# A change to a kernel

A Trainium2 kernel in raw Bass. Each change is traced through the code before it is run; then its result is given, and at the end why.

## The inputs

The reference program's inputs, by name, type and shape:

~~~text
x: float32 [4, 512, 512]
ctx_512: float32 [4, 512, 128]
L0_xattn_W0: float32 [8, 128, 64]
L0_xattn_a_self0: float32 [8, 64]
L0_xattn_a_neigh0: float32 [8, 64]
L0_xattn_b0: float32 [8, 64]
L0_xattn_W1: float32 [8, 512, 64]
L0_xattn_a_self1: float32 [8, 64]
L0_xattn_a_neigh1: float32 [8, 64]
L0_xattn_b1: float32 [8, 64]
L0_ffn_gate_w: float32 [8, 512]
L0_ffn_gate_proj: float32 [8, 352, 512]
L0_ffn_up_proj: float32 [8, 352, 512]
L0_ffn_down_proj: float32 [8, 512, 352]
L1_xattn_W_k: float32 [128, 128]
L1_xattn_b_k: float32 [128]
L1_xattn_ln_gamma: float32 [512]
L1_xattn_ln_beta: float32 [512]
L1_ffn_w_gate: float32 [512, 2048]
L1_ffn_w_up: float32 [512, 2048]
L1_ffn_w_down: float32 [2048, 512]
~~~

## The kernel

This version passes the check below. Parts that the changes do not touch are left out, as marked.

~~~python
from contextlib import ExitStack
from itertools import islice
import concourse.bass as bass
from concourse import mybir
F32 = mybir.dt.float32
F32R = mybir.dt.float32r
BF16 = mybir.dt.bfloat16
I32 = mybir.dt.int32
ALU = mybir.AluOpType
ACT = mybir.ActivationFunctionType
AX = mybir.AxisListType
P = 128
B, N, D = 4, 512, 512
T = B * N // P
TB = N // P
DC = D // P
CTX = 128
H, FO = 8, 64
E, FE = 8, 352
RE = -(-FE // P)
I = 2048
# ... lines 22 to 34 left out
def load_expert(sp, rt, dram, e, gate_up=True, down=True):
    at = slice(e, e + 1) if isinstance(e, int) else bass.ds(e, 1)
    for d in range(DC if gate_up else 0):
        sp.dma_start(rt["raw_gu"][:, d], dram["moe_gu"][at, :, d].rearrange("o p k f -> (o p) k f")
                     ).then_inc(rt["ld_gu"], 16)
    for r in range(RE if down else 0):
        sp.dma_start(rt["raw_dn"][:, r], dram["moe_dn"][at, :, r].rearrange("o p n -> (o p) n")
                     ).then_inc(rt["ld_dn"], 16)
class Chain:
    def __init__(self, eng, sem):
        self.eng, self.sem, self.n = eng, sem, 0
    def link(self, ins):
        self.n += 1
        ins.then_inc(self.sem, 1)
        self.eng.wait_ge(self.sem, self.n)
def product3(eng, out, lhs_hi, lhs_lo, rhs_hi, rhs_lo, start, stop):
    eng.matmul(out, lhs_hi, rhs_lo, start=start, stop=False)
# ... lines 52 to 58 stand in the diff
        self.mv = sb(tag + "mean_var", [P, T, 2], F32)
# ... lines 60 to 66 stand in the diff
        self.turned = sem(tag + "turned")
        self.hi_done = sem(tag + "hi_done")
        self.lo_done = sem(tag + "lo_done")
    def bank(self, t):
        return self.banks[self.order[t]]
    def dve_stats(self, chain, c):
        for i in range(TB):
            ins = chain.eng.bn_stats(self.stats[:, i, :], self.X[:, TB * c + i, :])
        chain.link(ins)
        for i in range(TB):
            ins = chain.eng.bn_aggr(self.mv[:, TB * c + i, :], self.stats[:, i, :])
        chain.link(ins)
        chain.eng.tensor_scalar(self.ve[:, TB * c:TB * c + TB], self.mv[:, TB * c:TB * c + TB, 1], EPS, None,
                                ALU.add).then_inc(self.var_ready, 1)
    def pool_rstd(self, eng, c):
        eng.wait_ge(self.var_ready, c + 1)
        s = slice(TB * c, TB * c + TB)
        eng.tensor_tensor(self.rstd[:, s], self.ve[:, s], self.negh[:, 0:TB], ALU.pow).then_inc(self.rstd_ready, 1)
# ... lines 85 to 94 left out
    def pool_rstd_for_act(self, eng, c):
        eng.wait_ge(self.var_ready, c + 1)
        s = slice(TB * c, TB * c + TB)
        eng.tensor_tensor(self.rstd[:, s], self.ve[:, s], self.negh[:, 0:TB], ALU.pow).then_inc(self.rstd_ready, 1)
        eng.wait_ge(self.rstd_ready, 2 * c + 1)
        eng.tensor_tensor(self.nmean[:, s], self.nmean[:, s], self.rstd[:, s], ALU.mult).then_inc(self.rstd_ready, 1)
    def act_norm(self, eng, t):
        if t % TB == 0:
            eng.wait_ge(self.rstd_ready, 2 * (t // TB) + 2)
        if t >= self.nb:
            eng.wait_ge(self.turned, t - self.nb + 1)
        eng.activation(self.xn[:, t % self.nb, :], self.X[:, t, :], ACT.Identity, bias=self.nmean[:, t:t + 1],
                       scale=self.rstd[:, t:t + 1]).then_inc(self.xn_ready, 1)
    def dve_norm(self, eng, t):
        if t % TB == 0:
            eng.wait_ge(self.rstd_ready, t // TB + 1)
        if t >= self.nb:
            eng.wait_ge(self.turned, t - self.nb + 1)
        eng.tensor_scalar(self.xn[:, t % self.nb, :], self.X[:, t, :], self.mv[:, t, 0:1], self.rstd[:, t:t + 1],
                          ALU.subtract, ALU.mult).then_inc(self.xn_ready, 1)
    def pe_turn(self, eng, t):
        bank = self.bank(t)
        eng.wait_ge(self.xn_ready, t + 1)
        before = [n for n in range(t) if self.order[n] == self.order[t]]
        if before:
            eng.wait_ge(self.lo_done, before[-1] + 1)
        for d in range(DC):
            ins = eng.transpose(bank[:, P * d:P * d + P], self.xn[:, t % self.nb, P * d:P * d + P], self.ident[:, :])
        ins.then_inc(self.turned, 1)
    def act_hi(self, eng, t, hi):
        eng.wait_ge(self.turned, t + 1)
        eng.copy(hi, self.bank(t).rearrange("p (d n) -> p d n", d=DC)).then_inc(self.hi_done, 1)
    def dve_lo(self, eng, t, hi, lo):
# ... lines 128 to 133 stand in the diff
        def sb(name, shape, dt=F32):
            return ctx.enter_context(nc.sbuf_tensor("g_" + name, shape, dt))
        sems = []
        def sem(name):
            sems.append(nc.alloc_semaphore(name="ga_" + name))
            return sems[-1]
        ps = outer["ps"]
        rows_dram, arg_dram = outer["gat_rows"], outer["gat_arg"]
        c_raw = sb("ctx_raw", [P, B, N])
        c_hi = sb("ctx_hi", [P, B, N], F32R)
        c_lo = sb("ctx_lo", [P, B, N], F32R)
        w_raw = sb("w_raw", [P, 1 + DC, D])
# ... lines 146 to 152 stand in the diff
        b1_lo = sb("b1_lo", [P, D], F32R)
# ... lines 154 to 170 left out
        wsum = sb("wsum", [P, 1 + DC, H])
# ... lines 172 to 178 left out
        per_part = sb("per_part", [P, 4])
# ... lines 180 to 185 stand in the diff
        first_made, first_ready = sem("first_made"), sem("first_ready")
# ... lines 187 to 194 stand in the diff
        arg2_got = [sem(f"arg2_got{b}") for b in range(B)]
        squared = sem("squared")
        h_done, h_exp, h_cut, h_made, h_hi_done, h_lo_done = (
# ... lines 198 to 204 stand in the diff
        with nc.Block() as block:
            @block.sync
            def _(sp):
                def load_ctx(b):
                    sp.dma_start(c_raw[:, b, :], dram["ctxT"][:, N * b:N * b + N]).then_inc(ld_c[b], 16)
# ... lines 210 to 220 left out
                for layer in range(2):
                    for j in range(2):
                        sp.dma_start(att[:, layer, j, :], dram[f"att{layer}"][j:j + 1, :].broadcast_to([P, D])
                                     ).then_inc(ld_att, 16)
# ... lines 225 to 230 stand in the diff
                    sp.dma_start(arg_dram[b].rearrange("(p i) o -> p (i o)", p=P), arg[:, TB * b:TB * b + TB]
                                 ).then_inc(arg_stored[b], 16)
                def store_rows(t):
                    sp.wait_ge(y_made, t + 1)
                    sp.dma_start(rows_dram[t // TB][P * (t % TB):P * (t % TB) + P, :], ybuf[:, t % 3, :]
                                 ).then_inc(y_stored[t % 3], 16)
                store_args(0)
                for t in range(T):
# ... lines 239 to 246 stand in the diff
                pool.wait_ge(first_made, 1)
                pool.memset(first_raw[0:1, :], 1.0).then_inc(first_made, 1)
                pool.memset(ident[:, :], 0.0).then_inc(pool_const, 1)
                pool.memset(negh[:, :], -0.5).then_inc(pool_const, 1)
                pool.wait_ge(pool_const, 2)
                pool.affine_select(out=ident[:, :], in_=ident[:, :], compare_op=ALU.not_equal, fill=1.0, base=0,
                                   pattern=[[-1, P]], channel_multiplier=1).then_inc(pool_const, 1)
                def second_arg(b):
                    pool.wait_ge(arg_stored[b], 16)
                    pool.wait_ge(place_made, 2 * b + 2)
                    for i in range(TB):
                        t = TB * b + i
# ... lines 259 to 300 stand in the diff
                    j = DC * b + fc
# ... lines 302 to 330 left out
                for b in range(B):
# ... lines 332 to 343 stand in the diff
                    act.wait_ge(ld_c[b], 16)
                    act.copy(c_hi[:, b, :], c_raw[:, b, :]).then_inc(c_hi_done, 1)
                def att_abs_of(layer):
                    act.activation(att[:, layer, :, :], att[:, layer, :, :], ACT.Abs).then_inc(att_abs, 1)
# ... lines 348 to 396 left out
                for t in range(T):
# ... lines 398 to 407 left out
                    if t in (1, 2):
# ... lines 409 to 415 stand in the diff
                link = chain.link
# ... lines 417 to 453 left out
                def row(t):
                    dve.wait_ge(f_cut, t + 1)
                    if t >= 3:
                        dve.wait_ge(y_stored[t % 3], 16 * (t // 3))
                    dve.scalar_tensor_tensor(out=ybuf[:, t % 3, :], in0=ubuf[:, t % 3, :], scalar=-1.0,
# ... lines 459 to 466 stand in the diff
                                      ALU.subtract).then_inc(w1_lo_done, 1)
                dve.wait_ge(w_hi_done, 1)
                dve.tensor_tensor(w_lo[:, 0, :], w_raw[:, 0, :], w_hi[:, 0, :].bitcast(F32),
                                  ALU.subtract).then_inc(w0_lo_done, 1)
# ... lines 471 to 496 left out
                for t in range(T):
# ... lines 498 to 510 left out
                    if t >= 1:
# ... lines 512 to 520 stand in the diff
                link(dve.tensor_reduce(emax[:, :], esum[:, :].rearrange("p (b f) -> p f b", b=B), AX.X, ALU.max))
                link(dve.tensor_scalar(ebits[:, :], emax[:, :].bitcast(I32), 23, None, ALU.arith_shift_right))
                link(dve.tensor_scalar(hcol[:, :], ebits[:, :], -126.0, LN2, ALU.add, ALU.mult))
                link(dve.tensor_scalar(emax[:, :], emax[:, :], EXP_SCALE, 1.0, ALU.mult, ALU.max))
# ... lines 525 to 527 left out
                link(dve.tensor_tensor(gap[:, :], top[:, :, 0], top[:, :, 1], ALU.subtract))
                link(dve.tensor_tensor(gap[:, :], gap[:, :], gap[:, :], ALU.mult))
                link(dve.tensor_scalar(gap[:, :], gap[:, :], (MASK / GAP_MIN) ** 2, None, ALU.mult))
                dve.wait_ge(squared, T)
# ... lines 532 to 539 stand in the diff
                link(dve.tensor_scalar(red[:, 3:5], red[:, 1:3], BOUND_MAX, None, ALU.is_le))
# ... lines 541 to 546 stand in the diff
    def __init__(self, eng, sem, per, turn):
        self.eng, self.sem, self.per, self.turn, self.n = eng, sem, per, turn, 0
    def link(self, ins):
        self.n += 1
        ins.then_inc(self.sem, 1)
        self.eng.wait_ge(self.sem, self.per * self.turn + self.n)
    def end(self):
        assert self.n == self.per, self.n
def gat_general(nc, outer, dram):
    X, ident, negh, ps = (outer[k] for k in ("X", "ident", "negh", "ps"))
    with ExitStack() as ctx:
        def sb(name, shape, dt=F32):
            return ctx.enter_context(nc.sbuf_tensor("gg_" + name, shape, dt))
        sems = []
        def sem(name):
            sems.append(nc.alloc_semaphore(name="gg_" + name))
            return sems[-1]
# ... lines 564 to 566 left out
        att = sb("att", [P, 2, 2, D])
# ... lines 568 to 607 left out
            def _(pool):
                pool.memset(pick_head[:, :, :], 0.0).then_inc(head_const, 1)
                pool.wait_ge(head_const, 1)
                pool.affine_select(out=pick_head[:, :, :], in_=pick_head[:, :, :], compare_op=ALU.not_equal, fill=1.0,
                                   base=0, pattern=[[-1, H], [0, P]], channel_multiplier=1).then_inc(head_const, 1)
                pool.wait_ge(var_ready, 1)
                for c in range(B):
                    s = slice(TB * c, TB * c + TB)
                    pool.tensor_tensor(rstd[:, s], rstd[:, s], negh[:, 0:TB], ALU.pow).then_inc(rstd_ready, 1)
# ... lines 617 to 746 left out
class Units:
    def __init__(self, tag, outer, U, R, slots, w_hi, w_lo, x_hi, x_lo, los):
        ps = outer["ps"]
        self.U, self.R, self.slots, self.los = U, R, slots, los
        self.w_hi, self.w_lo, self.x_hi, self.x_lo = w_hi, w_lo, x_hi, x_lo
        self.raw_gu, self.raw_dn, self.ld_gu, self.ld_dn = (outer[k] for k in ("raw_gu", "raw_dn", "ld_gu", "ld_dn"))
# ... lines 753 to 755 left out
        sem = outer["sem"]
# ... lines 757 to 836 left out
    def dve_hid(self, dve, u, c, r, sg, out):
        dve.wait_ge(self.silu, self.at(u, c, r) + 1)
        k = self.bank(c, r)
        dve.tensor_tensor(out, sg[:, k, :], self.UP[k], ALU.mult).then_inc(self.hid_made, 1)
# ... lines 841 to 859 stand in the diff
# ... lines 860 to 890 left out
# ... lines 891 to 913 stand in the diff
                pool.memset(before_p[:, :], 1.0).then_inc(const, 1)
                pool.memset(ones[:, :], 1.0).then_inc(const, 1)
                pool.iota(iota_i[:, :], [[1, P]], base=0, channel_multiplier=0).then_inc(const, 1)
                pool.iota(tok_i[:, :], [[P, T]], base=0, channel_multiplier=1).then_inc(const, 1)
                pool.wait_ge(const, 5)
                pool.affine_select(out=before_e[:, :, :], in_=before_e[:, :, :], compare_op=ALU.is_gt, fill=0.0, base=0,
# ... lines 920 to 951 stand in the diff
                pe.matmul(PRE[:, 0:T * E], before_p[:, :], k, start=True, stop=True)
                pe.matmul(TOT[:, 0:T * E], ones[:, :], k, start=True, stop=True).then_inc(counted, 1)
                pe.wait_ge(hot, 1)
                for j in range(J):
                    ins = pe.matmul(IDX[:, 0:2 * REAL], off_hot[:, j, :],
                                    blk_tok[:, j, :, :].rearrange("p w b -> p (w b)"), start=(j == 0),
                                    stop=(j == J - 1))
# ... lines 959 to 978 stand in the diff
            def _(dve):
                chain = Chain(dve, dve_chain)
# ... lines 981 to 1003 stand in the diff
                dve.tensor_tensor(gt[:, :, :, :], of_j, of_e, ALU.is_gt)
                link(dve.tensor_tensor(eq[:, :, :, :], of_j, of_e, ALU.is_equal))
                dve.tensor_tensor(lg[:, :, :], lg[:, :, :], per_e(lmax[:, :]), ALU.subtract).then_inc(shifted, 1)
                dve.wait_ge(const, 7)
# ... lines 1008 to 1090 left out
def moe(nc, outer, dram):
    X, ident, ps, sem, rt = (outer[k] for k in ("X", "ident", "ps", "sem", "route"))
    FP = RE * P
    kd = outer["kv"]
    with ExitStack() as ctx:
        def sb(name, shape, dt=F32):
            return ctx.enter_context(nc.sbuf_tensor("m_" + name, shape, dt))
# ... lines 1098 to 1119 left out
        gu_lo, dn_lo = sem("m_gu_lo"), sem("m_dn_lo")
        index_ready = sem("m_index_ready")
        gu_hi, dn_hi, ld_gu, ld_dn = rt["gu_hi"], rt["dn_hi"], rt["ld_gu"], rt["ld_dn"]
# ... lines 1123 to 1138 left out
        with nc.Block() as block:
            @block.sync
            def _(sp):
# ... lines 1142 to 1146 left out
                def body(g, j, i):
                    k = j % 2
                    sp.wait_ge(y_done, g + 2)
                    at = slice((g - 1) * P, g * P) if isinstance(g, int) else bass.ds((g - 1) * P, P)
                    sp.dma_start(rt["y_dram"][at, :], y[:, k, :]).then_inc(stored[k], 16)
# ... lines 1152 to 1158 stand in the diff
                for k in range(2):
                    sp.sem_inc(stored[k], 16)
# ... lines 1161 to 1165 left out
            def _(pool):
# ... lines 1167 to 1174 left out
                def split_down(e1, at):
                    pool.wait_ge(dn_hi, e1 + 1)
                    pool.tensor_tensor(rt["dn_w_lo"][:, at], rt["raw_dn"], rt["dn_w_hi"][:, at].bitcast(F32),
                                       ALU.subtract).then_inc(dn_lo, 1)
                def body(g, j, i):
                    if not isinstance(g, int):
                        pool.wait_ge(x_turned, g)
                        gather(g + 3, j % 4)
# ... lines 1183 to 1189 stand in the diff
                pipeline(pool, body)
# ... lines 1191 to 1194 left out
            def _(pe):
# ... lines 1196 to 1221 left out
                def body(g, j, i):
# ... lines 1223 to 1235 left out
                        turn_rows((j + 2) % 4, i + (j + 2) // 4 + 1)
# ... lines 1237 to 1242 stand in the diff
                pipeline(pe, body)
                turn_hidden(REAL - 1, 0)
                down(REAL - 1, 0, entries["last"])
            @block.scalar
            def _(act):
# ... lines 1248 to 1288 left out
            def _(dve):
# ... lines 1290 to 1304 left out
                        ins = dve.tensor_tensor(rt["gu_w_lo"][:, at, d], rt["raw_gu"][:, d].unsqueeze(1),
                                                rt["gu_w_hi"][:, at, d].bitcast(F32), ALU.subtract)
# ... lines 1307 to 1309 left out
                    dve.tensor_copy(rt["dn_w_hi"][:, at], rt["raw_dn"].unsqueeze(1)).then_inc(dn_hi, 1)
                def body(g, j, i):
# ... lines 1312 to 1317 left out
                    with dve.If((entry & NEXT) != 0):
                        split(number(entry), other(entry))
                        dve.wait_ge(down_done, g)
# ... lines 1321 to 1328 stand in the diff
                split_down(1, slice(1, 2))
# ... lines 1330 to 1335 left out
def image_attention(nc, outer, dram):
    X, ident, negh, ps, sem, rt = (outer[k] for k in ("X", "ident", "negh", "ps", "sem", "route"))
    with ExitStack() as ctx:
        def sb(name, shape, dt=F32):
            return ctx.enter_context(nc.sbuf_tensor("a_" + name, shape, dt))
        pair = [sb(f"pair{k}", [P, D]) for k in range(2 * TB)]
        x_hi = sb("x_hi", [P, 2, DC, N], F32R)
        x_lo = sb("x_lo", [P, 2, DC, N], F32R)
        kd = outer["kv"]
        c_raw, c_hi, c_lo, wk_hi, wk_lo, bk = (kd[k] for k in ("c_raw", "c_hi", "c_lo", "wk_hi", "wk_lo", "bk"))
# ... lines 1346 to 1363 left out
        norm = Norm("a_", sb, sem, X, ident, negh, [ps[:, 0, :], ps[:, 1, :]])
# ... lines 1365 to 1374 left out
        var_ready, rs_ready, y_ready, prob_ready, x_added = (
            sem("a_" + n) for n in ("svar_ready", "srs_ready", "y_ready", "prob_ready", "x_added"))
        dve_chain = sem("a_dve_chain")
# ... lines 1378 to 1381 left out
            def _(sp):
                sp.dma_start(gamma[:, :], dram["gamma"].broadcast_to([P, N])).then_inc(ld_row, 16)
                sp.dma_start(beta[:, :], dram["beta"].broadcast_to([P, N])).then_inc(ld_row, 16)
                sp.wait_ge(added, 4 * TB)
                for r in range(2):
                    sp.dma_start(outer["raw_gu"][:, r, :, :], dram["ffn_gu"][r]).then_inc(outer["ld_gu"][r], 16)
                for r in range(RQ):
                    sp.dma_start(outer["raw_dn"][:, r, :], dram["ffn_dn"][r]).then_inc(outer["ld_dn"][r], 16)
# ... lines 1390 to 1633 left out
    X, ident, negh, ps, sem = (outer[k] for k in ("X", "ident", "negh", "ps", "sem"))
    HN = N // 2
    with ExitStack() as ctx:
        def sb(name, shape, dt=F32):
            return ctx.enter_context(nc.sbuf_tensor("f_" + name, shape, dt))
# ... lines 1639 to 1652 left out
        norm = outer["ffn_norm"]
        tally = norm.xn[:, 0, :].bitcast(BF16).rearrange("p (r n) -> p r n", r=RQ)
        mag_ready, mag_free, masked, dve_chain = sem("f_mag_ready"), sem("f_mag_free"), sem("f_masked"), sem("f_dve_chain")
# ... lines 1656 to 1689 left out
            def _(pe):
                turns = iter(range(TB, T))
                def turn_two():
                    for t in islice(turns, 2):
                        norm.pe_turn(pe, t)
                turn_two()
                u.pe_gate_up(pe, 0, 0, tiles=range(1, RQ), first=True, between=turn_two)
                pe.wait_ge(norm.lo_done, T)
                u.pe_rest(pe)
# ... lines 1699 to 1817 left out
def build(nc, dram, out):
    with ExitStack() as ctx:
        def sem(name):
            return ctx.enter_context(nc.semaphore(name))
        def sb(name, shape, dt=F32):
            return ctx.enter_context(nc.sbuf_tensor(name, shape, dt))
        outer = {
            "sem": sem,
            "X": sb("x", [P, T, D]),
            "ident": sb("ident", [P, P]),
            "negh": sb("minus_half", [P, TB]),
            "flag": sb("flag", [1, 1], I32),
            "ps": ctx.enter_context(nc.psum_tensor("ps", [P, 8, 512], F32)),
            "ld_gu": [sem(f"ld_gate_up{r}") for r in range(2)],
            "ld_dn": [sem(f"ld_down{r}") for r in range(RQ)],
            "pool_const": sem("pool_const"),
# ... lines 1834 to 1838 left out
        route_ = outer["route"] = {
            "raw_gu": raw[:, 0:gu].rearrange("p (d k f) -> p d k f", d=DC, k=2),
            "raw_dn": raw[:, gu:gu + dn].rearrange("p (r n) -> p r n", r=RE),
            "slot": sb("slot", [P, 2 * T], I32),
# ... lines 1843 to 1848 stand in the diff
        }
        outer["gat_rows"] = [nc.dram_tensor(f"gat_rows{b}", (N, D), F32, kind="Internal").ap() for b in range(B)]
        outer["gat_arg"] = [nc.dram_tensor(f"gat_arg{b}", (N, 1), I32, kind="Internal").ap() for b in range(B)]
        gat_rows(nc, outer, dram)
# ... lines 1853 to 1858 stand in the diff
                                    ("wk_raw", [P, CTX], F32), ("wk_hi", [P, CTX], F32R), ("wk_lo", [P, CTX], F32R),
                                    ("bk", [P, 1], F32)):
                kv[name] = kv_inputs.enter_context(nc.sbuf_tensor("kv_" + name, shape, dt))
            for name, shape in (("gu_w", [P, 2, DC, 2, FE]), ("dn_w", [P, 2, RE, D])):
# ... lines 1863 to 1867 left out
            with ExitStack() as last:
                def sb_last(name, shape, dt=F32):
                    return last.enter_context(nc.sbuf_tensor(name, shape, dt))
                ps = outer["ps"]
# ... lines 1872 to 1879 left out
def kernel(x, ctx_512, L0_xattn_W0, L0_xattn_a_self0, L0_xattn_a_neigh0, L0_xattn_b0, L0_xattn_W1,
# ... lines 1881 to 1914 left out
    in_map, dram = {}, {}
    for name, v in arrays.items():
        in_map["in_" + name] = np.ascontiguousarray(v)
        dram[name] = nc.dram_tensor("in_" + name, v.shape, mybir.dt.from_np(v.dtype), kind="ExternalInput").ap()
# ... lines 1919 to 1922 left out
~~~

## The check

Each version is built for the chip and then run in the instruction-level simulator with its race detector on. The run must end, and the outputs must be finite and agree with the reference within bounds. A version can fail by a data race, a semaphore race, a deadlock, NaN or inf, wrong values, a read of memory that it has not written, or a refusal by the build. The simulator fills memory that was never written with NaN and refuses most reads of bytes that still belong to an earlier tile.

## Change 1, to the kernel above

~~~diff
--- before.py
+++ after.py
@@ -52,7 +52,7 @@
     eng.matmul(out, lhs_lo, rhs_hi, start=False, stop=False)
     return eng.matmul(out, lhs_hi, rhs_hi, start=False, stop=stop)
 class Norm:
-    def __init__(self, tag, sb, sem, X, ident, negh, banks, buffers=2, order=None):
+    def __init__(self, tag, sb, sem, X, ident, negh, banks, buffers=2, order=None, xn=None):
         self.order = order or [t % len(banks) for t in range(T)]
         self.X, self.ident, self.negh, self.banks, self.nb = X, ident, negh, banks, buffers
         self.stats = sb(tag + "stats", [P, TB, 6], F32)
@@ -60,7 +60,7 @@
         self.ve = sb(tag + "var_eps", [P, T], F32)
         self.rstd = sb(tag + "rstd", [P, T], F32)
         self.nmean = sb(tag + "minus_mean", [P, T], F32)
-        self.xn = sb(tag + "xn", [P, buffers, D], F32)
+        self.xn = sb(tag + "xn", [P, buffers, D], F32) if xn is None else xn
         self.var_ready = sem(tag + "var_ready")
         self.rstd_ready = sem(tag + "rstd_ready")
         self.xn_ready = sem(tag + "xn_ready")
@@ -128,6 +128,124 @@
         eng.wait_ge(self.hi_done, t + 1)
         eng.tensor_tensor(lo, self.bank(t).rearrange("p (d n) -> p d n", d=DC), hi.bitcast(F32),
                           ALU.subtract).then_inc(self.lo_done, 1)
+class Logits:
+    XN = 4
+    def __init__(self, sb, sem, outer, dram, x_hi, x_lo, turn_banks, LG, LT):
+        self.dram, self.rt = dram, outer["route"]
+        self.x_hi, self.x_lo, self.LG, self.LT, self.ident = x_hi, x_lo, LG, LT, outer["ident"]
+        self.norm = Norm("n_", sb, sem, outer["X"], outer["ident"], outer["negh"], turn_banks, self.XN)
+        self.gw_raw = sb("gw_raw", [P, DC, E], F32)
+        self.gw_hi = sb("gw_hi", [P, DC, E], F32R)
+        self.gw_lo = sb("gw_lo", [P, DC, E], F32R)
+        self.lgT = sb("lgT", [E, N], F32)
+        self.ld_gw, self.gw_hi_done, self.gw_lo_done = sem("ld_gw"), sem("gw_hi_done"), sem("gw_lo_done")
+        self.lg_done, self.lgT_done, self.lt_done, self.lg_made = (
+            sem(n) for n in ("lg_done", "lgT_done", "lt_done", "lg_made"))
+        self.xn_stored = [sem(f"xn_stored{k}") for k in range(self.XN)]
+    def sp_load(self, sp):
+        sp.dma_start(self.gw_raw[:, :, :], self.dram["gate_w"]).then_inc(self.ld_gw, 16)
+    def sp_store(self, sp, t):
+        k = t % self.XN
+        sp.wait_ge(self.norm.xn_ready, t + 1)
+        sp.dma_start(self.rt["xn_dram"][P * t:P * t + P, :], self.norm.xn[:, k, :]).then_inc(self.xn_stored[k], 16)
+    def sp_stored(self, sp):
+        for k in range(self.XN):
+            sp.wait_ge(self.xn_stored[k], 16 * T // self.XN)
+    def act_gate(self, act):
+        act.wait_ge(self.ld_gw, 16)
+        act.copy(self.gw_hi[:, :, :], self.gw_raw[:, :, :]).then_inc(self.gw_hi_done, 1)
+    def dve_gate(self, dve):
+        dve.wait_ge(self.gw_hi_done, 1)
+        dve.tensor_tensor(self.gw_lo[:, :, :], self.gw_raw[:, :, :], self.gw_hi[:, :, :].bitcast(F32),
+                          ALU.subtract).then_inc(self.gw_lo_done, 1)
+    def act_norm(self, act, t):
+        if t >= self.XN:
+            act.wait_ge(self.xn_stored[t % self.XN], 16 * (t // self.XN))
+        self.norm.act_norm(act, t)
+    def act_hi(self, act, t):
+        c, i = divmod(t, TB)
+        if i == 0 and c >= 1:
+            act.wait_ge(self.lg_done, c)
+        self.norm.act_hi(act, t, self.x_hi[:, :, P * i:P * i + P])
+    def dve_lo(self, dve, t):
+        s = slice(P * (t % TB), P * (t % TB) + P)
+        self.norm.dve_lo(dve, t, self.x_hi[:, :, s], self.x_lo[:, :, s])
+    def pe_logits(self, pe, c):
+        pe.wait_ge(self.norm.lo_done, TB * (c + 1))
+        if c == 0:
+            pe.wait_ge(self.gw_lo_done, 1)
+        if c >= 1:
+            pe.wait_ge(self.lgT_done, c)
+        for d in range(DC):
+            ins = product3(pe, self.LG[0:E, :], self.gw_hi[:, d, :], self.gw_lo[:, d, :], self.x_hi[:, d, :],
+                           self.x_lo[:, d, :], d == 0, d == DC - 1)
+        ins.then_inc(self.lg_done, 1)
+    def act_logits(self, act, c):
+        act.wait_ge(self.lg_done, c + 1)
+        if c >= 1:
+            act.wait_ge(self.lt_done, c)
+        act.copy(self.lgT[:, :], self.LG[0:E, :]).then_inc(self.lgT_done, 1)
+    def pe_turn_logits(self, pe, c):
+        pe.wait_ge(self.lgT_done, c + 1)
+        for i in range(TB):
+            t = TB * c + i
+            ins = pe.transpose(self.LT[:, E * t:E * t + E], self.lgT[:, P * i:P * i + P], self.ident[0:E, 0:E])
+        ins.then_inc(self.lt_done, 1)
+    def dve_logits(self, dve, c):
+        dve.wait_ge(self.lt_done, c + 1)
+        dve.tensor_copy(self.rt["lg"][:, TB * c:TB * c + TB, :],
+                        self.LT[:, E * TB * c:E * TB * (c + 1)].rearrange("p (t e) -> p t e", e=E)
+                        ).then_inc(self.lg_made, 1)
+def route_logits(nc, outer, dram):
+    with ExitStack() as ctx:
+        sems = []
+        def sb(name, shape, dt=F32):
+            return ctx.enter_context(nc.sbuf_tensor("rl_" + name, shape, dt))
+        def sem(name):
+            sems.append(nc.alloc_semaphore(name="rl_" + name))
+            return sems[-1]
+        ps = outer["ps"]
+        x_hi, x_lo = sb("x_hi", [P, DC, N], F32R), sb("x_lo", [P, DC, N], F32R)
+        lo = Logits(sb, sem, outer, dram, x_hi, x_lo, [ps[:, k, :] for k in range(4)], ps[:, 4, :], ps[:, 5, :])
+        norm, dve_chain = lo.norm, sem("dve_chain")
+        with nc.Block() as block:
+            @block.sync
+            def _(sp):
+                lo.sp_load(sp)
+                for t in range(T):
+                    lo.sp_store(sp, t)
+                lo.sp_stored(sp)
+            @block.gpsimd
+            def _(pool):
+                for c in range(B):
+                    norm.pool_rstd_for_act(pool, c)
+            @block.tensor
+            def _(pe):
+                for c in range(B):
+                    for i in range(TB):
+                        norm.pe_turn(pe, TB * c + i)
+                    lo.pe_logits(pe, c)
+                    lo.pe_turn_logits(pe, c)
+            @block.scalar
+            def _(act):
+                lo.act_gate(act)
+                for c in range(B):
+                    for i in range(TB):
+                        lo.act_norm(act, TB * c + i)
+                        lo.act_hi(act, TB * c + i)
+                    lo.act_logits(act, c)
+            @block.vector
+            def _(dve):
+                chain = Chain(dve, dve_chain)
+                lo.dve_gate(dve)
+                for c in range(B):
+                    norm.dve_stats_for_act(chain, c)
+                    for i in range(TB):
+                        lo.dve_lo(dve, TB * c + i)
+                    lo.dve_logits(dve, c)
+                dve.wait_ge(lo.lg_made, B)
+        nc.clear_and_free_semaphores(sems)
+        nc.all_engine_barrier()
 def gat_rows(nc, outer, dram):
     X, ident, negh, flag = outer["X"], outer["ident"], outer["negh"], outer["flag"]
     with ExitStack() as ctx:
@@ -146,7 +264,7 @@
         w_hi = sb("w_hi", [P, 1 + DC, D], F32R)
         w_lo = sb("w_lo", [P, 1 + DC, D], F32R)
         att = sb("att", [P, 2, 2, D])
-        scaled_w = sb("scaled_w", [P, 2, D])
+        scaled_w = sb("scaled_w", [P, 1 + DC, D])
         b0_col = sb("b0_col", [P, DC])
         b1_row = sb("b1_row", [P, D])
         b1_hi = sb("b1_hi", [P, D], F32R)
@@ -180,6 +298,8 @@
         red = sb("red", [1, 8])
         HBANK = [ps[:, k, :] for k in range(4)]
         FBANK = [ps[:, 4 + k, :] for k in range(4)]
+        lo = Logits(sb, sem, outer, dram, c_hi[:, :, :], c_lo[:, :, :], HBANK[0:3], HBANK[3], FBANK[0])
+        norm = lo.norm
         ld_x = [sem(f"ld_x{b}") for b in range(B)]
         ld_c = [sem(f"ld_c{b}") for b in range(B)]
         ld_w0, ld_w1, ld_b0, ld_b1, ld_att = (sem("ld_" + n) for n in ("w0", "w1", "b0", "b1", "att"))
@@ -187,8 +307,7 @@
         w_hi_done, w0_lo_done, w1_lo_done = sem("w_hi_done"), sem("w0_lo_done"), sem("w1_lo_done")
         c_hi_done, c_lo_done = sem("c_hi_done"), sem("c_lo_done")
         b1_hi_done, b1_lo_done = sem("b1_hi_done"), sem("b1_lo_done")
-        att_abs, att_sum, scaled_ready, scaled_free = (
-            sem(n) for n in ("att_abs", "att_sum", "scaled_ready", "scaled_free"))
+        att_abs, att_sum, scaled_ready = sem("att_abs"), sem("att_sum"), sem("scaled_ready")
         top_done, idx_done, arg_made, place_made = (
             sem(n) for n in ("top_done", "idx_done", "arg_made", "place_made"))
         arg_stored = [sem(f"arg_stored{b}") for b in range(B)]
@@ -198,7 +317,7 @@
             sem(n) for n in ("h_done", "h_exp", "h_cut", "h_made", "h_hi_done", "h_lo_done"))
         f_done, f_exp, f_cut, y_made = sem("f_done"), sem("f_exp"), sem("f_cut"), sem("y_made")
         y_stored = [sem(f"y_stored{k}") for k in range(3)]
-        rows_ready, x_added = sem("rows_ready"), sem("x_added")
+        x_added = [sem(f"x_added{b}") for b in range(B)]
         dve_chain = sem("dve_chain")
         bounds_ready, bounds_turned = sem("bounds_ready"), sem("bounds_turned")
         pool_const = outer["pool_const"]
@@ -225,6 +344,7 @@
                 load_x(2)
                 load_ctx(3)
                 load_x(3)
+                lo.sp_load(sp)
                 load_expert(sp, outer["route"], dram, 0)
                 def store_args(b):
                     sp.wait_ge(arg_made, b + 1)
@@ -239,8 +359,14 @@
                     store_rows(t)
                     if t % TB == 0 and t // TB + 1 < B:
                         store_args(t // TB + 1)
+                    if t == T - 2:
+                        for i in range(TB):
+                            lo.sp_store(sp, i)
+                for t in range(TB, T):
+                    lo.sp_store(sp, t)
                 for k in range(3):
                     sp.wait_ge(y_stored[k], 16 * len(range(k, T, 3)))
+                lo.sp_stored(sp)
             @block.gpsimd
             def _(pool):
                 pool.memset(first_raw[:, :], 0.0).then_inc(first_made, 1)
@@ -259,42 +385,40 @@
                         pool.indirect_dma_start(out=arg2[:, t:t + 1], out_offset=None, in_=arg_dram[b],
                                                 in_offset=bass.IndirectOffsetOnAxis(ap=place[:, t:t + 1], axis=0)
                                                 ).then_inc(arg2_got[b], 16)
-                def scale_w(k):
-                    layer = min(k, 1)
-                    if k < 2:
-                        pool.wait_ge(att_abs, layer + 1)
-                        pool.tensor_tensor(att[:, layer, 0, :], att[:, layer, 0, :], att[:, layer, 1, :],
-                                           ALU.add).then_inc(att_sum, 1)
-                        pool.wait_ge(att_sum, layer + 1)
-                    if k >= 2:
-                        pool.wait_ge(scaled_free, k - 1)
-                    pool.tensor_tensor(scaled_w[:, k % 2, :], w_raw[:, k, :], att[:, layer, 0, :],
-                                       ALU.mult).then_inc(scaled_ready, 1)
+                def scale_w(layer):
+                    pool.wait_ge(att_abs, layer + 1)
+                    pool.tensor_tensor(att[:, layer, 0, :], att[:, layer, 0, :], att[:, layer, 1, :],
+                                       ALU.add).then_inc(att_sum, 1)
+                    pool.wait_ge(att_sum, layer + 1)
+                    for k in ((0,), range(1, 1 + DC))[layer]:
+                        pool.tensor_tensor(scaled_w[:, k, :], w_raw[:, k, :], att[:, layer, 0, :],
+                                           ALU.mult).then_inc(scaled_ready, 1)
                 def add_rows(b):
-                    pool.wait_ge(rows_ready, b + 1)
+                    for k in range(3):
+                        pool.wait_ge(y_stored[k], 16 * len(range(k, TB * b + TB, 3)))
                     pool.wait_ge(arg2_got[b], 16 * TB)
                     pool.wait_ge(squared, TB * b + TB)
                     for i in range(TB):
                         t = TB * b + i
                         pool.indirect_dma_start(out=X[:, t, :], out_offset=None, in_=rows_dram[b],
                                                 in_offset=bass.IndirectOffsetOnAxis(ap=arg2[:, t:t + 1], axis=0),
-                                                compute_op=ALU.add).then_inc(x_added, 16)
-                def rows_of(b):
-                    for k in range(3):
-                        pool.wait_ge(y_stored[k], 16 * len(range(k, TB * b + TB, 3)))
-                    pool.sem_inc(rows_ready, 1)
+                                                compute_op=ALU.add).then_inc(x_added[b], 16)
                 second_arg(0)
-                for k in range(1 + DC):
-                    scale_w(k)
                 second_arg(1)
-                rows_of(0)
                 add_rows(0)
                 second_arg(2)
+                add_rows(1)
                 second_arg(3)
-                for b in range(1, B):
-                    rows_of(b)
-                    add_rows(b)
-                pool.wait_ge(x_added, 16 * T)
+                scale_w(0)
+                norm.pool_rstd_for_act(pool, 0)
+                add_rows(2)
+                scale_w(1)
+                norm.pool_rstd_for_act(pool, 1)
+                add_rows(3)
+                norm.pool_rstd_for_act(pool, 2)
+                norm.pool_rstd_for_act(pool, 3)
+                for b in range(B):
+                    pool.wait_ge(x_added[b], 16 * TB)
             @block.tensor
             def _(pe):
                 def hidden(b, fc):
@@ -332,12 +456,26 @@
                     for m in range(TB):
                         if b + 1 < B:
                             hidden(b + 1, m)
+                        if b == B - 1 and m == 2:
+                            pe.wait_ge(pool_const, 3)
+                            for i in range(3):
+                                norm.pe_turn(pe, i)
+                        if b == B - 1 and m == 3:
+                            norm.pe_turn(pe, 3)
                         features(b, m)
-                pe.wait_ge(pool_const, 3)
-                pe.wait_ge(bounds_ready, 1)
-                for j in range(3):
-                    ins = pe.transpose(HBANK[0][0:1, P * j:P * j + P], per_part[:, j:j + 1], ident[:, :])
-                ins.then_inc(bounds_turned, 1)
+                pe.wait_ge(y_made, T)
+                lo.pe_logits(pe, 0)
+                lo.pe_turn_logits(pe, 0)
+                for c in range(1, B):
+                    for i in range(TB):
+                        norm.pe_turn(pe, TB * c + i)
+                    lo.pe_logits(pe, c)
+                    lo.pe_turn_logits(pe, c)
+                    if c == 1:
+                        pe.wait_ge(bounds_ready, 1)
+                        for j in range(3):
+                            ins = pe.transpose(FBANK[1][0:1, P * j:P * j + P], per_part[:, j:j + 1], ident[:, :])
+                        ins.then_inc(bounds_turned, 1)
             @block.scalar
             def _(act):
                 def ctx_hi(b):
@@ -409,7 +547,27 @@
                         if t == 1:
                             act.wait_ge(ld_att, 64)
                         att_abs_of(t - 1)
+                    if t == 3:
+                        lo.act_gate(act)
+                    if t == 13:
+                        for i in range(TB):
+                            lo.act_norm(act, i)
+                    if t == 14:
+                        act.wait_ge(h_done, T)
+                        for i in range(3):
+                            lo.act_hi(act, i)
+                lo.act_hi(act, 3)
                 row_cut(T - 1)
+                for i in range(TB):
+                    lo.act_norm(act, TB + i)
+                lo.act_logits(act, 0)
+                for c in range(1, B):
+                    for i in range(TB):
+                        lo.act_hi(act, TB * c + i)
+                    lo.act_logits(act, c)
+                    if c + 1 < B:
+                        for i in range(TB):
+                            lo.act_norm(act, TB * (c + 1) + i)
             @block.vector
             def _(dve):
                 chain = Chain(dve, dve_chain)
@@ -459,8 +617,11 @@
                                              in1=FBANK[t % 4], op0=ALU.mult, op1=ALU.max).then_inc(y_made, 1)
                 def weight_sums(k):
                     dve.wait_ge(scaled_ready, k + 1)
-                    dve.tensor_reduce(wsum[:, k, :], scaled_w[:, k % 2, :].rearrange("p (h o) -> p h o", h=H), AX.X,
-                                      ALU.add, apply_absolute_value=True).then_inc(scaled_free, 1)
+                    return dve.tensor_reduce(wsum[:, k, :], scaled_w[:, k, :].rearrange("p (h o) -> p h o", h=H), AX.X,
+                                             ALU.add, apply_absolute_value=True)
+                def stats(c):
+                    dve.wait_ge(x_added[c], 16 * TB)
+                    norm.dve_stats_for_act(chain, c)
                 def w1_lo(d):
                     dve.wait_ge(w_hi_done, d + 2)
                     dve.tensor_tensor(w_lo[:, 1 + d, :], w_raw[:, 1 + d, :], w_hi[:, 1 + d, :].bitcast(F32),
@@ -512,9 +673,21 @@
                         row(t - 1)
                     if j < T:
                         hidden_lo(j)
-                    if 4 <= t < 5 + DC:
-                        weight_sums(t - 4)
+                    if t == 3:
+                        lo.dve_gate(dve)
+                    if t == 12:
+                        stats(0)
+                    if t == 14:
+                        stats(1)
+                        for i in range(3):
+                            lo.dve_lo(dve, i)
+                lo.dve_lo(dve, 3)
                 row(T - 1)
+                for i in range(TB):
+                    lo.dve_lo(dve, TB + i)
+                for k in range(DC):
+                    weight_sums(k)
+                link(weight_sums(DC))
                 link(dve.tensor_reduce(wmax[:, :], wsum[:, :, :], AX.X, ALU.max))
                 link(dve.tensor_reduce(cmax[:, :], c_raw[:, :, :], AX.XY, ALU.max, apply_absolute_value=True))
                 link(dve.tensor_tensor(per_part[:, 1:2], cmax[:, :], wmax[:, 0:1], ALU.mult))
@@ -532,8 +705,15 @@
                 link(dve.tensor_scalar(msq[:, :], msq[:, :], 1.0 / N, EPS, ALU.mult, ALU.add))
                 link(dve.tensor_tensor(gap[:, :], gap[:, :], msq[:, :], ALU.is_ge))
                 dve.tensor_reduce(per_part[:, 0:1], gap[:, :], AX.X, ALU.min).then_inc(bounds_ready, 1)
+                stats(2)
+                lo.dve_logits(dve, 0)
+                lo.dve_logits(dve, 1)
+                for i in range(TB):
+                    lo.dve_lo(dve, 2 * TB + i)
+                lo.dve_logits(dve, 2)
+                stats(3)
                 dve.wait_ge(bounds_turned, 1)
-                turned = HBANK[0]
+                turned = FBANK[1]
                 dve.tensor_reduce(red[:, 0:1], turned[0:1, 0:P], AX.X, ALU.min)
                 dve.tensor_reduce(red[:, 1:2], turned[0:1, P:2 * P], AX.X, ALU.add)
                 link(dve.tensor_reduce(red[:, 2:3], turned[0:1, 2 * P:3 * P], AX.X, ALU.add))
@@ -541,6 +721,10 @@
                 link(dve.tensor_tensor(red[:, 3:4], red[:, 3:4], red[:, 4:5], ALU.mult))
                 link(dve.tensor_tensor(red[:, 3:4], red[:, 3:4], red[:, 0:1], ALU.mult))
                 dve.tensor_copy(flag[:, :], red[:, 3:4])
+                for i in range(TB):
+                    lo.dve_lo(dve, 3 * TB + i)
+                lo.dve_logits(dve, 3)
+                dve.wait_ge(lo.lg_made, B)
         nc.clear_and_free_semaphores(sems)
         nc.all_engine_barrier()
 class LoopChain:
@@ -841,19 +1025,12 @@
     def dve_wait_acc(self, dve, u, c, i):
         dve.wait_ge(self.acc_done, 16 * u + (4 * c + i + 1))
 def route(nc, outer, dram):
-    X, ident, negh, ps, sem, rt = (outer[k] for k in ("X", "ident", "negh", "ps", "sem", "route"))
+    ps, sem, rt = (outer[k] for k in ("ps", "sem", "route"))
     J = 2 * T
-    XN = 4
     with ExitStack() as ctx:
         def sb(name, shape, dt=F32):
             return ctx.enter_context(nc.sbuf_tensor("r_" + name, shape, dt))
-        x_hi = sb("x_hi", [P, DC, N], F32R)
-        x_lo = sb("x_lo", [P, DC, N], F32R)
-        gw_raw = sb("gw_raw", [P, DC, E])
-        gw_hi = sb("gw_hi", [P, DC, E], F32R)
-        gw_lo = sb("gw_lo", [P, DC, E], F32R)
-        lgT = outer["kv"]["c_raw"][0:E, :]
-        lg = sb("lg", [P, T, E])
+        lg = rt["lg"]
         lmax = sb("lmax", [P, T])
         ex = sb("ex", [P, T, E])
         gt = sb("gt", [P, T, E, E])
@@ -891,23 +1068,11 @@
         tok_sum = sb("tok_sum", [P, REAL])
         tabf = sb("tabf", [1, 3, REAL])
         tcmp = sb("tcmp", [1, REAL, E])
-        norm = Norm("r_", sb, sem, X, ident, negh, [ps[:, k, :] for k in (0, 1, 6, 7)], XN)
-        LG, LT, PRE, TOT, IDX = ps[:, 2, :], ps[:, 3, :], ps[:, 4, :], ps[:, 5, :], ps[:, 6, :]
-        ld_gw, gw_hi_done, gw_lo_done, const = sem("r_ld_gw"), sem("r_gw_hi_done"), sem("r_gw_lo_done"), sem("r_const")
-        lg_done, lgT_done, lt_done, shifted, exped = (
-            sem("r_" + n) for n in ("lg_done", "lgT_done", "lt_done", "shifted", "exped"))
+        PRE, TOT, IDX = ps[:, 4, :], ps[:, 5, :], ps[:, 6, :]
+        const, shifted, exped = sem("r_const"), sem("r_shifted"), sem("r_exped")
         kept, counted, hot, idx_done, dve_chain = (
             sem("r_" + n) for n in ("kept", "counted", "hot", "idx_done", "dve_chain"))
-        xn_stored = [sem(f"r_xn_stored{k}") for k in range(XN)]
         with nc.Block() as block:
-            @block.sync
-            def _(sp):
-                sp.dma_start(gw_raw[:, :, :], dram["gate_w"]).then_inc(ld_gw, 16)
-                for t in range(T):
-                    sp.wait_ge(norm.xn_ready, t + 1)
-                    sp.dma_start(rt["xn_dram"][P * t:P * t + P, :], norm.xn[:, t % XN, :]).then_inc(xn_stored[t % XN], 16)
-                for k in range(XN):
-                    sp.wait_ge(xn_stored[k], 16 * T // XN)
             @block.gpsimd
             def _(pool):
                 pool.memset(before_e[:, :, :], 1.0).then_inc(const, 1)
@@ -920,32 +1085,8 @@
                                    pattern=[[1, E], [-1, E]], channel_multiplier=0).then_inc(const, 1)
                 pool.affine_select(out=before_p[:, :], in_=before_p[:, :], compare_op=ALU.is_gt, fill=0.0, base=0,
                                    pattern=[[1, P]], channel_multiplier=-1).then_inc(const, 1)
-                for c in range(B):
-                    norm.pool_rstd(pool, c)
-                pool.wait_ge(rt["gu_hi"], DC)
-                pool.tensor_tensor(rt["gu_w_lo"][:, 0], rt["raw_gu"], rt["gu_w_hi"][:, 0].bitcast(F32),
-                                   ALU.subtract)
-                pool.wait_ge(rt["dn_hi"], 1)
-                pool.tensor_tensor(rt["dn_w_lo"][:, 0], rt["raw_dn"], rt["dn_w_hi"][:, 0].bitcast(F32),
-                                   ALU.subtract)
             @block.tensor
             def _(pe):
-                for c in range(B):
-                    for i in range(TB):
-                        norm.pe_turn(pe, TB * c + i)
-                    pe.wait_ge(norm.lo_done, TB * (c + 1))
-                    if c == 0:
-                        pe.wait_ge(gw_lo_done, 1)
-                    if c >= 1:
-                        pe.wait_ge(lgT_done, c)
-                    for d in range(DC):
-                        ins = product3(pe, LG[0:E, :], gw_hi[:, d, :], gw_lo[:, d, :], x_hi[:, d, :], x_lo[:, d, :],
-                                       d == 0, d == DC - 1)
-                    ins.then_inc(lg_done, 1)
-                pe.wait_ge(lgT_done, B)
-                for t in range(T):
-                    ins = pe.transpose(LT[:, E * t:E * t + E], lgT[:, P * t:P * t + P], ident[0:E, 0:E])
-                ins.then_inc(lt_done, 1)
                 pe.wait_ge(const, 7)
                 pe.wait_ge(kept, 1)
                 k = keep[:, :, :].rearrange("p t e -> p (t e)")
@@ -959,20 +1100,10 @@
                 ins.then_inc(idx_done, 1)
             @block.scalar
             def _(act):
-                act.wait_ge(ld_gw, 16)
-                act.copy(gw_hi[:, :, :], gw_raw[:, :, :]).then_inc(gw_hi_done, 1)
-                for c in range(B):
-                    for i in range(TB):
-                        if i == 0 and c >= 1:
-                            act.wait_ge(lg_done, c)
-                        norm.act_hi(act, TB * c + i, x_hi[:, :, P * i:P * i + P])
-                    act.wait_ge(lg_done, c + 1)
-                    act.copy(lgT[:, N * c:N * c + N], LG[0:E, :]).then_inc(lgT_done, 1)
-                    if c == B - 1:
-                        act.wait_ge(rt["ld_gu"], 16 * DC)
-                        act.copy(rt["gu_w_hi"][:, 0], rt["raw_gu"]).then_inc(rt["gu_hi"], DC)
-                        act.wait_ge(rt["ld_dn"], 16 * RE)
-                        act.copy(rt["dn_w_hi"][:, 0], rt["raw_dn"]).then_inc(rt["dn_hi"], 1)
+                act.wait_ge(rt["ld_gu"], 16 * DC)
+                act.copy(rt["gu_w_hi"][:, 0], rt["raw_gu"]).then_inc(rt["gu_hi"], DC)
+                act.wait_ge(rt["ld_dn"], 16 * RE)
+                act.copy(rt["dn_w_hi"][:, 0], rt["raw_dn"]).then_inc(rt["dn_hi"], 1)
                 act.wait_ge(shifted, 1)
                 act.activation(ex[:, :, :], lg[:, :, :], ACT.Exp).then_inc(exped, 1)
             @block.vector
@@ -981,23 +1112,6 @@
                 link = chain.link
                 def per_e(a, shape=(P, T, E)):
                     return a.unsqueeze(2).broadcast_to(list(shape))
-                norm.dve_stats(chain, 0)
-                dve.wait_ge(gw_hi_done, 1)
-                dve.tensor_tensor(gw_lo[:, :, :], gw_raw[:, :, :], gw_hi[:, :, :].bitcast(F32),
-                                  ALU.subtract).then_inc(gw_lo_done, 1)
-                for c in range(B):
-                    if c + 1 < B:
-                        norm.dve_stats(chain, c + 1)
-                    for i in range(TB + 2):
-                        t = TB * c + i
-                        if i < TB:
-                            if t >= XN:
-                                dve.wait_ge(xn_stored[t % XN], 16 * (t // XN))
-                            norm.dve_norm(dve, t)
-                        if i >= 2:
-                            norm.dve_lo(dve, t - 2, x_hi[:, :, P * (i - 2):P * (i - 1)], x_lo[:, :, P * (i - 2):P * (i - 1)])
-                dve.wait_ge(lt_done, 1)
-                link(dve.tensor_copy(lg[:, :, :], LT[:, 0:T * E].rearrange("p (t e) -> p t e", e=E)))
                 link(dve.tensor_reduce(lmax[:, :], lg[:, :, :], AX.X, ALU.max))
                 of_e = lg[:, :, :].unsqueeze(3).broadcast_to([P, T, E, E])
                 of_j = lg[:, :, :].unsqueeze(2).broadcast_to([P, T, E, E])
@@ -1152,7 +1266,10 @@
                     entry = table(sp, g)
                     with sp.If((entry & MORE) != 0):
                         reload((entry & (NEXT - 1)).with_bounds(min_val=1, max_val=E - 2))
-                load_expert(sp, rt, dram, 1)
+                sp.wait_ge(gu_lo, 1)
+                load_expert(sp, rt, dram, 1, down=False)
+                sp.wait_ge(dn_lo, 1)
+                load_expert(sp, rt, dram, 1, gate_up=False)
                 sp.dma_start(kd["wk_raw"][:, :], dram["wkT"]).then_inc(kd["loaded"], 16)
                 sp.dma_start(kd["bk"][:, :], dram["bk"]).then_inc(kd["loaded"], 16)
                 sp.dma_start(kd["c_raw"][:, :], dram["ctxT"]).then_inc(kd["loaded"], 16)
@@ -1183,7 +1300,6 @@
                     entry = table(pool, g)
                     with pool.If((entry & NEXT) != 0):
                         split_down(number(entry), other(entry))
-                pool.sem_inc(dn_lo, 1)
                 for g in range(4):
                     gather(g, g)
                 split_down(1, slice(1, 2))
@@ -1237,6 +1353,7 @@
                     down(g - 1, 1 - k, last)
                 turn_rows(0, 1)
                 pe.wait_ge(x_lo_done, 1)
+                pe.wait_ge(gu_lo, 1)
                 product(GATE, 0, slice(0, 1), 0).then_inc(gate_done, 1)
                 product(UP, 0, slice(0, 1), 1).then_inc(up_done, 1)
                 turn_rows(1, 1)
@@ -1321,8 +1438,13 @@
                         split_down(number(entry), other(entry))
                 dve.memset(hid[:, :, :], 0.0).then_inc(hid_made, 2)
                 dve.wait_ge(hid_made, 2)
-                dve.sem_inc(gu_lo, 1)
+                dve.wait_ge(gu_hi, DC)
+                dve.tensor_tensor(rt["gu_w_lo"][:, 0], rt["raw_gu"], rt["gu_w_hi"][:, 0].bitcast(F32),
+                                  ALU.subtract).then_inc(gu_lo, 1)
                 rows_lo(0, 0)
+                dve.wait_ge(dn_hi, 1)
+                dve.tensor_tensor(rt["dn_w_lo"][:, 0], rt["raw_dn"], rt["dn_w_hi"][:, 0].bitcast(F32),
+                                  ALU.subtract).then_inc(dn_lo, 1)
                 hidden(0, 0)
                 rows_lo(1, 1)
                 split(1, slice(1, 2))
@@ -1843,6 +1965,7 @@
             "weight": sb("weight", [P, T, 2]),
             "token": sb("token", [P, REAL + 1], I32),
             "table": sb("table", [1, REAL], I32),
+            "lg": sb("logits", [P, T, E]),
             "xn_dram": nc.dram_tensor("xn_scratch", (B * N, D), F32, kind="Internal").ap(),
             "y_dram": nc.dram_tensor("y_scratch", (REAL * P, D), F32, kind="Internal").ap(),
             **{k: sem("e_" + k) for k in ("ld_gu", "ld_dn", "gu_hi", "dn_hi")},
@@ -1853,6 +1976,7 @@
         holds = nc.values_load(outer["flag"][0:1, 0:1], min_val=0, max_val=1)
         with nc.If(holds == 0):
             gat_general(nc, outer, dram)
+            route_logits(nc, outer, dram)
         with ExitStack() as kv_inputs, ExitStack() as experts:
             kv = outer["kv"] = {"loaded": sem("kv_loaded"), "hi": sem("kv_hi")}
             for name, shape, dt in (("c_raw", [P, B * N], F32), ("c_hi", [P, B * N], F32R), ("c_lo", [P, B * N], F32R),
~~~

### Trace

1. Hunks in order.
- `Norm` takes an optional `xn`.
- `Logits` and `route_logits` are new: four `xn` slots, gate weights, `lgT` [8,512], banks `LG` and `LT`, and semaphores `ld_gw` to `xn_stored`.
- `gat_rows`: `scaled_w` grows to five rows. `Logits` sits on `c_hi`, `c_lo`, `HBANK[0:3]`, `HBANK[3]` and `FBANK[0]`. `scaled_free` and `rows_ready` go, and `x_added` becomes one semaphore per batch.
- SP, Pool, PE, ACT and DVE in `gat_rows` interleave the logits. The bounds transposes move to `FBANK[1]`.
- `route` loses its norm, logits and Pool splits; `lg` moves to `rt["lg"]`.
- `moe`: DVE makes slot 0 of `gu_w_lo` and `dn_w_lo`; SP waits on `gu_lo` and `dn_lo`; PE waits on `gu_lo`.
- `build`: `lg` is added, and `route_logits` runs after `gat_general`.

2. Can the new Pool order stall? It is `second_arg(0)`, `second_arg(1)`, `add_rows(0)`, `second_arg(2)`, `add_rows(1)`, `second_arg(3)`, `scale_w(0)`, rstd(0). `second_arg(3)` needs `store_args(3)`, which SP issues at t=8 after `y_made` 9; DVE makes row 8 at its t=9. DVE first waits for Pool on the new path at t=12, `stats(0)`, needing `x_added[0]` 64, which comes before `second_arg(3)`. At t=14 `stats(1)` needs `x_added[1]`: rows 0 to 7, also early. The places of `place_made` 8 and `arg_made` 4 are left out, so on the printed lines no cycle appears.

3. Is there a cycle around the last batch? PE at b=3, m=2 waits for `xn_ready` 1 to 3, from ACT t=13, after features(3,1) was issued. Turns 0, 1, 2 go to HBANK 0, 1, 2. features(3,2) follows and does not need `act_hi`. ACT t=14 waits for `h_done` 16 and copies tiles 0 to 2; DVE t=14 does `dve_lo` 0 to 2. PE m=3: tile 3 has order 3%3=0, so it waits `lo_done` 1, given by DVE t=14. Then features(3,3). ACT `act_hi(3)` needs `turned` 4. It closes.

4. Are `c_hi` and the H banks free? `act.wait_ge(h_done, T)` precedes the first write to `c_hi`, and `dve_lo` waits for `hi_done`, so `c_lo` follows too. Turn 0 overwrites HBANK[0] after features(3,0) has been issued, which contracts over the hidden rows of batch 3; its exact waits are left out. `cmax` reads `c_raw`, which is not reused.

5. Do tiles 4 to 15 progress? `act_norm(4)` wants `xn_stored[0]` 16: SP stores tiles 0 to 3 at t=14, after `y_made` 15, which DVE gives at t=15. Pool rstd(1) follows `add_rows(2)` and `scale_w(1)`; all inputs exist. `act_logits(0)` waits `lg_done` 1; PE gives it after `y_made` 16 and `lo_done` 4. For c=1, bank order is 1, 2, 0, 1, with `lo_done` waits 2, 3, 4, 5; DVE runs `dve_lo` 4 to 7 right after `row(15)`. PE then waits `bounds_ready`, given before `stats(2)`. rstd(2) follows `stats(2)`, and tiles 8 to 11 go through. `stats(3)` needs `x_added[3]`, from row 15's store, and precedes `dve_lo(12)`; ACT's `act_norm(12)` comes after `act_logits(2)`. No circle.

6. Slot reuse. `xn` slot k is rewritten after `xn_stored[k]` at 16*(t//4) and after `turned` t-3; one store per slot is in flight. `LG` is rewritten after `lgT_done` c, `lgT` after `lt_done` c, and `x_hi` after `lg_done` c. The final value 64 is met by four stores per slot.

7. Is `LT` guarded as a bank? `pe_turn_logits(1)` writes FBANK[0], columns 32 to 63, waiting only `lgT_done` 2. `dve_logits(0)` reads columns 0 to 31 of the same bank after `lt_done` 1, and stands after `stats(2)`. PE's path needs `lo_done` 8, which precedes `dve_logits(0)` on DVE, so nothing orders these two. The Trainium skill's PSUM page says to guard by bank and quadrant, disjoint columns colliding too. The bytes are disjoint. DVE, before that read, does five weight sums, a long linked bounds chain and `stats(2)`, while PE needs twelve matmuls, one ACT copy and four transposes. An actual overlap in time is thus improbable; only a detector that treats an unordered bank pair as a race would object.

8. Other chunks of `LT`: turn 2 needs `lo_done` 12, issued on DVE behind `dve_logits(1)`, and turn 3 needs `lo_done` 16, behind `dve_logits(2)`. In `route_logits` each `dve_logits(c)` precedes the `dve_lo` of c+1. The suspicion stays with one pair.

9. Removed waits: `scaled_free` goes with the double buffer, as five rows are written once. `rows_ready` is replaced by direct `y_stored` waits, and `row` allows one store per slot in flight, so these counts are unambiguous. `x_added[b]` is waited at its full 64.

10. Expert 0's low parts. DVE waits `gu_hi` 4, writes `gu_w_lo`, and increments `gu_lo` to 1; PE has `pe.wait_ge(gu_lo, 1)`. SP reloads `raw_gu` after `gu_lo` 1 and `raw_dn` after `dn_lo` 1. Does PE's `down(0)` see `dn_w_lo`? Its wait is left out, but it needs the hidden rows from `hidden(0, 0)`, which stands behind the `dn_lo` instruction on the strictly FIFO DVE queue. The removed `sem_inc` counts are replaced one for one. Pool's `split_down(1)` needs `dn_hi` 2, which depends on the load gated by `dn_lo` 1, so the second increment is ordered.

11. `rt["lg"]` is written by four `dve_logits` before the closing barrier, then read by `route`. `gat_rows` grows by about 16 KiB per partition (`xn` 8, `lgT` 2, `scaled_w` 6) plus small pieces; the total cannot be formed from the printed lines. Operands are legal: GpSimd touches SBUF only, and `ident[0:E, 0:E]` fits `lgT`.

12. Weighing: every wait has a producer, reused bytes are guarded, and the moved splits are ordered. The riskiest new access is `dve_logits(0)` beside `pe_turn_logits(1)` in FBANK[0]; disjoint columns and the long DVE chain before it keep them apart, though no semaphore does. The forecast is a pass, with a bank-level race as the main alternative.

Verdict before the run: it passes the check (chance of passing: 57 in 100).

### Result

The version failed with a data race.

~~~text
PsumBankConflict: PSUM bank conflict (core 0): DVE READ(ps) and the earlier PE WRITE(ps) both use PSUM bank 4, partitions 0-31, and nothing orders them: the earlier instruction is PE instruction #336 and engine DVE is only synchronized with PE instructions through #320.
Prior Instruction I-730 :  PE Matmult out=[dt.float32@ps_set+2104:[[4096, 128], [1, 8]]] in=[dt.float32@ident_set:[[128, 8], [1, 8]], dt.float32@g_lgT_set+384:[[512, 8], [1, 128]]] start_tensor_calc=True stop_tensor_calc=True is_transpose=True tile_size=(32, 128) tile_position=(0, 0)  update:S[ga_lt_done]++1
Current Instruction I-1482 : DVE TensorCopy wait:S[ga_lt_done]>=1 out=[dt.float32@logits_set:[[128, 128], [1, 32]]] in=[dt.float32@ps_set+2048:[[4096, 128], [1, 32]]]  update:S[ga_lg_made]++1
~~~

## Trying a fix

Step 7 names this pair. Output `ps_set+2104` is bank 4, column 56: the `i = 3` transpose of `pe_turn_logits(1)`. The read from `ps_set+2048` is `dve_logits(0)`, its wait `lt_done` 1. PE must wait for `lg_made` c.

~~~diff
--- before.py
+++ after.py
@@ -188,4 +188,6 @@
     def pe_turn_logits(self, pe, c):
         pe.wait_ge(self.lgT_done, c + 1)
+        if c >= 1:
+            pe.wait_ge(self.lg_made, c)
         for i in range(TB):
             t = TB * c + i
~~~

Each chunk's transposes into `LT` now follow the DVE read of the chunk before. The risk is a deadlock: `dve_logits(0)` stands behind `bounds_ready` and `stats(2)`, but neither needs `pe_turn_logits(1)`, and `dve_logits(1)` and `dve_logits(2)` each precede the `dve_lo` calls that PE needs for the next chunk. No space is added. What remains is a second fault in left-out lines or in `moe`, which this stop could have hidden. Chance of passing: 82 in 100.

The patched version passed the check.

The pass confirms that this unordered pair was the check's only complaint; the patched version was not run on a chip. The wait cures it. PE can no longer run the transposes of `pe_turn_logits(1)` before DVE has passed the bounds chain, `stats(2)` and `dve_logits(0)`; the bounds transposes behind them now wait as long. "PE must wait for `lg_made` c" is too strong: `dve_logits(0)` placed before `dve_lo` 4 would order the pair through `lo_done` 8. That the wait could not deadlock rested partly on left-out lines, such as `dve_stats_for_act`.

## Why change 1 failed

The skill's PSUM page gives the rule: order accesses by bank and quadrant, disjoint columns included. The earlier kernel transposed all tiles in one run and read them once after `lt_done`.

On a chip, accesses that overlap in time raise `PSUM_COLLISION`, and the read may return wrong data. Whether these two would overlap was not run.

The trace in hindsight. Step 7 found the exact pair, bank and missing order, and even cited the page that disjoint columns collide. It then set this aside with "An actual overlap in time is thus improbable; only a detector that treats an unordered bank pair as a race would object." The printed check runs with its race detector on and judges ordering, so estimated timing closes nothing. The message has the PE write as the earlier instruction, which is the order that the estimate expected; it reports that nothing enforces that order.

Step 12 repeats the error: "disjoint columns and the long DVE chain before it keep them apart, though no semaphore does". A long DVE chain is not a wait.

The question that decides is which wait ties the two accesses, in either direction, and step 7 had already answered it with none. Step 8's closing of the later chunks holds, and its "one pair" is the whole fault that the check found: the patched version passed with that pair ordered.

To carry over. When a single PSUM evacuation is split into chunks that share a bank and a 32-partition quadrant, find for each chunk's read a semaphore path to or from the next chunk's PE write; disjoint columns and a long instruction chain in between do not supply one.
